# A change to a kernel

A Trainium2 kernel in raw Bass. Each change is traced through the code before it is run; then its result is given, and at the end why.

## The inputs

The reference program's inputs, by name, type and shape:

~~~text
x: float32 [4096, 128]
adj: float32 [4096, 4096]
L0_gnn_W1: float32 [64, 128]
L0_gnn_W2: float32 [64, 64]
L0_gnn_W3: float32 [64, 128]
L0_gnn_U1: float32 [2, 128, 128]
L0_gnn_U2: float32 [2, 128, 128]
L0_gnn_ln_g: float32 [128]
L0_gnn_ln_b: float32 [128]
~~~

## The kernel

This version passes the check below. Parts that the changes do not touch are left out, as marked.

~~~python
import math
from contextlib import ExitStack
import concourse.bass as bass
from concourse import mybir
FP32 = mybir.dt.float32
FP32R = mybir.dt.float32r
BF16 = mybir.dt.bfloat16
INT32 = mybir.dt.int32
ALU = mybir.AluOpType
ACT = mybir.ActivationFunctionType
AX = mybir.AxisListType
def gnn_kernel(
# ... lines 13 to 25 left out
):
    N, D = x.shape
    DA = w1.shape[0]
    STEPS = u1T.shape[1]
    P = 128
    T = N // P
    BI = adjT.shape[3]
    NB = N // BI
    TB = BI // P
    JT = N // P
    UNIT = 1024
    NU = N // UNIT
    UB = TB * NU
    MU = JT // 2
    CHUNK = 256
    CU = UNIT // CHUNK
    NC8 = NU * CU * 8
# ... lines 43 to 45 left out
    RING = 4
    JQ = JT // 8
    PARTS = JT // JQ
    assert JT == 2 * UB
    assert UB % 3 == 1 and NB % 3 == 2
# ... lines 51 to 53 left out
    assert (1 - TOP_P) / N > 2.0 ** -15.5
# ... lines 55 to 62 left out
    SWEEPS = 1 + -(-(N - P * PAIRS) // (P * (PAIRS - 1)))
    LIST = N + (PAIRS - 1) * P
    LAG1 = 3
    HALF = N // 2
# ... lines 67 to 69 left out
    with ctx:
        def sb(name, shape, dt=FP32):
            return ctx.enter_context(nc.sbuf_tensor(name, shape, dt))
        def pb(name, shape, dt=FP32):
            return ctx.enter_context(nc.psum_tensor(name, shape, dt))
        def sem(name):
            return ctx.enter_context(nc.semaphore(name))
        xa_dram = nc.dram_tensor("xa_dram", [N, D], FP32, kind="Internal").ap()
        list_dram = [nc.dram_tensor(f"list_dram{s}", [LIST, 2], INT32, kind="Internal").ap() for s in range(STEPS)]
        cut_dram = [nc.dram_tensor(f"cut_dram{s}", [N, 1], FP32, kind="Internal").ap() for s in range(STEPS)]
# ... lines 80 to 86 left out
        xaT = sb("xaT", [D, N])
        kA = sb("kA", [P, N], FP32R)
        kB = sb("kB", [DA + 2, N], FP32R)
        mq = sb("mq", [P, 2, 2, BI], FP32R)
        qA, qB = mq[:, 0, 0, :], mq[:, 0, 1, :]
        adj_in = sb("adj_in", [P, RING, JQ, BI])
# ... lines 93 to 109 left out
        before = sb("before", [P, P])
        ids = sb("ids", [P, T, 2], INT32)
        fresh = sb("fresh", [P, LIST // P * 2], INT32)
        cand = sb("cand", [P, 2, NC8])
# ... lines 114 to 120 left out
        umax = sb("umax", [P, T * NU])
        usum = sb("usum", [P, T * NU])
        ud = sb("ud", [P, UB])
        ue = sb("ue", [P, UB])
# ... lines 125 to 134 left out
        place = sb("place", [P, T], INT32)
# ... lines 136 to 167 left out
        hend = sb("hend", [P, 1])
        htarget2 = sb("htarget2", [P, 1])
        hlow = sb("hlow", [P, 1])
        h8 = sb("h8", [P, 1])
        hkept = sb("hkept", [P, 1])
        hnumber = sb("hnumber", [P, 1])
        hflag = sb("hflag", [P, 1])
        hflags = sb("hflags", [P, 1], INT32)
        hmid = sb("hmid", [P, 1])
        hlog = sb("hlog", [P, 1])
        hround = sb("hround", [P, 2])
        hcut = sb("hcut", [P, 1])
        hnorm = sb("hnorm", [P, 1])
        ends = sb("ends", [P, PAIRS])
        allowed = sb("allowed", [P, PAIRS])
        hq = sb("hq", [P, 2, P], FP32R)
        hqA, hqB = hq[:, 0, :], hq[:, 1, :]
        xgT = sb("xgT", [D, P])
        gids = sb("gids", [P, 2, 2], INT32)
        xgs = sb("xgs", [P, 2, D])
        hrefs = sb("hrefs", [P, 2])
        htops = sb("htops", [P, 2])
        hcuts = sb("hcuts", [P, 2])
        hnorms = sb("hnorms", [P, 2])
        hpart = sb("hpart", [P, 2])
        hrun = sb("hrun", [P, NEXT])
        hkeep = sb("hkeep", [P, NEXT])
        parts = sb("parts", [P, TB, 6])
        moments = sb("moments", [P, TB, 2])
        nmean = sb("nmean", [P, TB])
        offset = sb("offset", [P, TB])
# ... lines 199 to 204 stand in the diff
            return mq[rows, bass.ds(i % 2, 1), 1, :].rearrange("p o c -> p (o c)")
        rowexp = adj_in[:].rearrange("p (h r) a b -> p h (r a b)", h=2)
        natural = adj_in[:].rearrange("p (h r) a b -> p h (r a b)", h=2)
        flowT = z[:].rearrange("p t d -> p (t d)")
        NAT = N // 4
        NAT_LAG = 6
        ZT = TB // 2
        rest_in = ebuf[:, 0:N // UNIT, :].rearrange("p a b -> p (a b)").rearrange("p (k c e) -> p c k e", k=8, c=N // CHUNK)
        spare = xf[:].rearrange("p (a t) d -> p a (t d)", a=N // UNIT)
        part_rest = spare[:, 0:2, :].rearrange("p a b -> p (a b)")
        part_in = part_rest.rearrange("p (k c e) -> p c k e", k=8, c=HALF // CHUNK)
        def raw_unit(n):
            return ebuf[:, n % 3, :]
        def kept_unit(n):
            return (ebuf[:, 3, :], spare[:, 2, :], spare[:, 3, :])[n % 3]
        rest = ebuf[:, 0:N // UNIT, :].rearrange("p a b -> p (a b)")
        psL = [pb(f"psL{b}", [P, UNIT]) for b in range(3)]
        psO = pb("psO", [P, BI])
        psT = pb("psT", [P, TB, D])
        psQ = psT[:].rearrange("p t d -> p (t d)")
        psS = psQ
        z_pair = psT[:].rearrange("p (e w) d -> p e w d", w=2)
        loaded = sem("loaded")
        loaded_first = sem("loaded_first")
        ready = sem("ready")
        pool_c = sem("pool_c")
        met = sem("met")
        chain_p = sem("chain_p")
        w_ps, w_sb = sem("w_ps"), sem("w_sb")
        chain_v = sem("chain_v")
# ... lines 235 to 240 stand in the diff
            names += ["r_q_ps", "r_q_hi", "r_q_lo", "r_q_hi2", "r_q_lo2", "r_l_ps", "r_exp_done", "r_o_sb"]
            names += ["umax", "adj_used", "self_in"]
            names += ["st_rel", "st_prob", "st_half", "st_ehalf", "st_hard", "st_cut", "st_before", "st_tally", "st_place"]
            names += ["listed", "cut_out", "counted"]
            names += ["h_gid", "h_x", "h_ref", "h_xt", "h_xts", "h_q", "h_qhi", "h_qlo",
                      "h_flag", "h_flags", "h_mid", "h_log", "h_cut", "h_norm", "h_out"]
            names += ["m_q_ps", "m_q_hi", "m_q_lo", "m_o_sb"]
            names += ["norm_in", "cut_in", "cut_used", "masked", "mixed"]
            if s == 0:
                names += ["h_l", "h_exp", "h_done", "m_l_ps", "m_exp_done"]
# ... lines 251 to 257 stand in the diff
            if s == 0:
                signals["nat_in"] = [sem(f"nat_in_{k}") for k in range(2)]
            return signals
        S = [step_sems(s) for s in range(STEPS)]
        block = ctx.enter_context(nc.Block())
        LOADS_FIRST, LOADS = 5, 5
        def cols(i, w=BI):
            return bass.ds(i * w, w)
        def buffer(k, units):
            return 1 if k == units - 1 and units % 3 == 1 else k % 3
        def user_before(k, units):
            before = [b for b in range(-units, k) if buffer(b % units, units) == buffer(k, units)]
            return before[-1]
        def slot(k, units):
            return k * units // 16
        def sweep_slots():
            order = []
            for i in range(NB):
                for u in range(MU):
                    order.append(("mix", i * MU + u))
                    if i % 2 == 0 and i // 2 < PAIRS - 2 and PREP_LOGITS <= u < PREP_LOGITS + NU:
                        order.append(("tile", i // 2, u - PREP_LOGITS))
            order += [("tile", PAIRS - 2, n) for n in range(NU)]
            return {use: w for w, use in enumerate(order)}
        SLOT = sweep_slots()
        SW, AHEAD = len(SLOT), 2 * NU
        PT = PAIRS - 1
        def prepared_in(p):
            return p + 2 if p < PAIRS - 2 else PT + 1
        def tile_slot(c):
            return (1, 0, 1, 0, 0)[c]
        def sorted_views(s):
# ... lines 290 to 296 left out
        def _(sp):
# ... lines 298 to 303 left out
            for s in range(STEPS):
                sp.dma_start(list_dram[s].rearrange("(p t) c -> p (t c)", p=P), fresh[:]).then_inc(wiped, 16)
            for s in range(STEPS):
                g = S[s]
                def rank_loads(i, first):
                    for r in range(PARTS):
                        if not (first and r < RING):
                            sp.wait_ge(g["adj_used"], i * PARTS + r - RING + 1)
# ... lines 312 to 314 left out
                        sp.dma_start(adj_in[:, r % RING], adjT[i, :, r * JQ:(r + 1) * JQ, :]).then_inc(g["adj_in"][r % RING], 16)
# ... lines 316 to 364 left out
                else:
# ... lines 366 to 380 left out
                    with sp.Fori(0, sweeps) as r:
# ... lines 382 to 385 left out
                            result_store(r, i - 1)
                        result_store(r, NB - 2)
                        result_store(r, NB - 1)
                        sp.wait_ge(stored, r * (16 * NB) + 16 * NB + 16)
                        sp.sem_inc(met, 1)
        @block.gpsimd
        def _(pool):
            n = 0
            def link(ins):
                nonlocal n
                n += 1
                ins.then_inc(pool_c, 1)
                pool.wait_ge(pool_c, n)
            link(nc.gpsimd.memset(fresh[:], NONE))
            pool.sem_inc(ready, 1)
            link(nc.gpsimd.memset(ones[:], 1.0))
            link(nc.gpsimd.memset(ident[:], 0.0))
            link(nc.gpsimd.memset(xg[:], 0.0))
            link(nc.gpsimd.memset(href[:], 0.0))
            link(nc.gpsimd.memset(htop[:], 1.0))
            link(nc.gpsimd.memset(xgs[:], 0.0))
            link(nc.gpsimd.memset(hrefs[:], 0.0))
            link(nc.gpsimd.memset(htops[:], 1.0))
            for p in range(PAIRS):
                link(nc.gpsimd.memset(allowed[:, p:p + 1], (PT * P - 1) / 2 - P * (p + 1)))
            link(nc.gpsimd.affine_select(out=ident[:], in_=ident[:], compare_op=ALU.not_equal, fill=1.0,
                                         base=0, pattern=[[-1, P]], channel_multiplier=1))
            link(nc.gpsimd.affine_select(out=before[:], in_=ones[:], compare_op=ALU.is_gt, fill=0.0,
                                         base=0, pattern=[[1, P]], channel_multiplier=-1))
            link(nc.gpsimd.iota(ids[:, :, 0], pattern=[[P, T]], base=0, channel_multiplier=1))
            link(nc.gpsimd.iota(ids[:, :, 1], pattern=[[1, T]], base=0, channel_multiplier=T))
# ... lines 417 to 422 stand in the diff
                source = x if s == 0 else xa_dram
                if s == 0:
                    pool.wait_ge(wiped, 16 * STEPS)
                def add_self(i):
                    pool.wait_ge(g["adj_in"][i % RING], (i * (PARTS // RING) + i // RING) * 16 + 16)
                    pool.sem_inc(met, 1)
                    for t in range(TB):
                        square = adj_in[:, i % RING, t, t * P:(t + 1) * P]
                        last = nc.gpsimd.tensor_tensor(square, square, ident[:], ALU.add)
                        last.then_inc(g["self_in"], 1)
                def add_x(i, h):
                    pool.wait_ge(g["r_zo_sb"], 2 * i + h + 1)
                    pool.sem_inc(met, 1)
# ... lines 436 to 457 stand in the diff
                pool.wait_ge(g["counted"], 1)
                if s == 0:
                    tiles = pool.value_load(count[0:1, 0:1], min_val=1, max_val=T)
                    def gather(n):
                        pool.dma_start(gid[:], list_dram[s][bass.ds(n * P, P), :]).then_inc(g["h_gid"], 16)
                        pool.wait_ge(g["h_gid"], n * 16 + 16)
                        pool.sem_inc(met, 1)
                        for dst, src, at in ((xg, source, 0), (href, cut_dram[s], 0), (htop, top_dram[s], 1)):
                            if dst is href:
                                pool.wait_ge(g["cut_out"], 48 * NB)
                            nc.gpsimd.indirect_dma_start(
                                out=dst[:], out_offset=None, in_=src,
                                in_offset=bass.IndirectOffsetOnAxis(ap=gid[:, at:at + 1], axis=0),
                                bounds_check=N - 1, oob_is_err=False).then_inc(g["h_x"], 16)
                    gather(0)
                    with pool.Fori(0, tiles) as c:
                        pool.wait_ge(g["h_x"], c * 48 + 48)
                        pool.sem_inc(met, 1)
                        link(nc.gpsimd.tensor_copy(gid_out[:], gid[:]))
                        link(nc.gpsimd.tensor_copy(htop_out[:], htop[:]))
                        nc.gpsimd.tensor_copy(href_out[:], href[:]).then_inc(g["h_ref"], 1)
                        pool.wait_ge(g["h_ref"], c + 1)
                        pool.wait_ge(g["h_xt"], c + 1)
                        pool.wait_ge(g["h_exp"], c * NU + NU)
                        pool.sem_inc(met, 1)
                        gather(c + 1)
                        pool.wait_ge(g["h_cut"], c + 1)
                        pool.wait_ge(g["h_norm"], c + 1)
                        pool.wait_ge(g["h_x"], c * 48 + 96)
                        pool.sem_inc(met, 1)
                        nc.gpsimd.indirect_dma_start(
                            out=cut_dram[s], out_offset=bass.IndirectOffsetOnAxis(ap=gid_out[:, 0:1], axis=0),
                            in_=hcut[:], in_offset=None, bounds_check=N - 1, oob_is_err=False).then_inc(g["h_out"], 16)
                        nc.gpsimd.indirect_dma_start(
                            out=norm_dram[s], out_offset=bass.IndirectOffsetOnAxis(ap=gid_out[:, 1:2], axis=0),
                            in_=hnorm[:], in_offset=None, bounds_check=N - 1, oob_is_err=False).then_inc(g["h_out"], 16)
                        pool.wait_ge(g["h_out"], c * 32 + 32)
                    pool.sem_inc(g["h_done"], 1)
                else:
                    sweeps = pool.value_load(count[0:1, 0:1], min_val=1, max_val=SWEEPS)
                    def gather_tile(r, c):
# ... lines 499 to 501 left out
                        pool.dma_start(gids[:, st, :], list_dram[s][bass.ds(r * (PT * P) + c * P, P), :]).then_inc(g["h_gid"], 16)
                        pool.wait_ge(g["h_gid"], r * (PT * 16) + (c + 1) * 16)
                        pool.sem_inc(met, 1)
                        nc.gpsimd.indirect_dma_start(
                            out=xgs[:, st, :], out_offset=None, in_=source,
                            in_offset=bass.IndirectOffsetOnAxis(ap=gids[:, st, 0:1], axis=0),
                            bounds_check=N - 1, oob_is_err=False).then_inc(g["h_x"], 16)
                        pool.wait_ge(g["cut_out"], 64 * NB)
                        for dst, src in ((hrefs, ref_dram), (htops, top_dram[s])):
                            nc.gpsimd.indirect_dma_start(
                                out=dst[:, st:st + 1], out_offset=None, in_=src,
                                in_offset=bass.IndirectOffsetOnAxis(ap=gids[:, st, 1:2], axis=0),
                                bounds_check=N - 1, oob_is_err=False).then_inc(g["h_ref"], 16)
                    def tile_store(r, c):
# ... lines 516 to 519 left out
                        pool.sem_inc(met, 1)
                        nc.gpsimd.indirect_dma_start(
                            out=cut_dram[s], out_offset=bass.IndirectOffsetOnAxis(ap=gids[:, st, 0:1], axis=0),
                            in_=hcuts[:, st:st + 1], in_offset=None, bounds_check=N - 1, oob_is_err=False).then_inc(g["h_out"], 16)
                        nc.gpsimd.indirect_dma_start(
                            out=norm_dram[s], out_offset=bass.IndirectOffsetOnAxis(ap=gids[:, st, 1:2], axis=0),
                            in_=hnorms[:, st:st + 1], in_offset=None, bounds_check=N - 1, oob_is_err=False).then_inc(g["h_out"], 16)
# ... lines 527 to 535 left out
                    def add_rows(r, i):
                        pool.wait_ge(g["centred"], r * NB + i + 1)
                        pool.sem_inc(met, 1)
# ... lines 539 to 563 left out
        def _(pe):
# ... lines 565 to 568 left out
            for s in range(STEPS):
# ... lines 570 to 609 left out
                def rank_block(i, prev, more, turn):
                    def adj_with(k):
                        counts = (0,) + (2,) * 8 + (3, 3) + (2,) * 5
                        assert len(counts) == UB and sum(counts) == JT
                        return range(sum(counts[:k]), sum(counts[:k + 1]))
                    def adj_part(j):
                        r = j // JQ
                        if j % JQ == 0:
                            pe.wait_ge(g["adj_in"][r % RING], (i * (PARTS // RING) + r // RING) * 16 + 16)
                            if r == i:
                                pe.wait_ge(g["self_in"], (i + 1) * TB)
                        last = nc.tensor.matmul(psO[:], fs[:, j, :], adj_in[:, r % RING, j % JQ, :],
# ... lines 622 to 627 left out
                    for t in range(TB):
                        if t == TB - 1:
                            pe.wait_ge(g["r_q_lo2"], i + 1)
                        for u in range(NU):
                            k = t * NU + u
                            if k == UB - 2 and more:
# ... lines 634 to 636 left out
                            if not (prev is None and k < 3):
                                pe.wait_ge(g["r_exp_done"], i * UB + k - 2)
# ... lines 639 to 645 left out
                            if prev is not None:
                                if k == slot(2, UB):
                                    pe.wait_ge(g["r_q_lo2"], i + 1)
                                if s == 0 and k == slot(4, UB):
                                    to_rows(prev)
                                if s > 0 and k == slot(3, UB):
                                    z_terms(prev, 0)
                                if s > 0 and k == slot(8, UB):
                                    z_terms(prev, 1)
                                if k == slot(12, UB):
# ... lines 656 to 758 left out
                else:
# ... lines 760 to 766 left out
                    def tile_logits(r, c, n, bank):
# ... lines 768 to 774 left out
                        last.then_inc(g["slot_full"], 1)
# ... lines 776 to 778 left out
                    def slot_free(r, w):
                        pe.wait_ge(g["slot_read"], r * SW + AHEAD + max(w - 2, 0))
                    def mix_q(r, i):
                        nc.tensor.matmul(psQ, wq[:], xaT[:, cols(i)], start=True, stop=True).then_inc(g["m_q_ps"], 1)
                    def mix_logits(r, i, u):
# ... lines 784 to 791 left out
                        last.then_inc(g["slot_full"], 1)
# ... lines 793 to 807 left out
                    def sweep_block(r, i):
# ... lines 809 to 811 left out
                        for u in range(MU):
# ... lines 813 to 821 left out
                            if u == 5 and i > 0:
                                if i % 2 == 1 and p < PT:
                                    pe.wait_ge(g["h_read"], r * PT + p + 2)
# ... lines 825 to 838 left out
                    for n in range(NU):
                        if n >= 3:
                            pe.wait_ge(g["slot_read"], n - 2)
# ... lines 842 to 844 left out
                    for n in range(NU):
                        pe.wait_ge(g["slot_read"], NU + n - 2)
                        tile_logits(0, 1, n, (NU + n) % 3)
                    tile_flag(0, 0)
                    with pe.Fori(0, sweeps) as r:
                        pe.wait_ge(g["h_qlo"], r * PT + 2)
                        pe.wait_ge(g["h_read"], r * PT + 1)
# ... lines 852 to 865 left out
        def _(act):
# ... lines 867 to 869 left out
            for s in range(STEPS):
# ... lines 871 to 912 left out
                def rank_block(i, prev, more, turn):
                    for t in range(TB):
                        for u in range(NU):
                            k = t * NU + u
                            if prev is not None and k == slot(4, UB):
                                stats_prob(prev)
                            act.wait_ge(g["umax"], i * UB + k + 1)
                            ps = psL[(turn + k) % 3]
                            nc.scalar.activation(ps[:], ps[:], ACT.Exp, bias=umax[:, bass.ds(i * UB + k, 1)],
                                                 scale=1.0, accum_out=usum[:, bass.ds(i * UB + k, 1)]).then_inc(g["r_exp_done"], 1)
                            if k == UB - 4 and more:
                                q_hi(g["r_q_ps"], g["r_q_hi"], i + 1, 0, TB - 1)
                            if k == UB - 2:
                                rank_o_copy(i)
                            if k == UB - 1 and more:
                                q_hi(g["r_q_ps"], g["r_q_hi2"], i + 1, TB - 1, TB)
                            if prev is not None:
                                if k == slot(5, UB):
                                    if s == 0:
                                        rows_copy(prev)
                                if s > 0 and k in (slot(3, UB), slot(8, UB)):
                                    other_copy(prev, 0 if k == slot(3, UB) else 1)
                                if k == slot(10, UB):
# ... lines 936 to 999 left out
                else:
# ... lines 1001 to 1007 left out
                    def tile_exp(r, c, n, bank, ready_at):
                        if n == 0:
                            act.wait_ge(g["h_ref"], r * (PT * 32) + (c + 1) * 32)
                        act.wait_ge(g["slot_full"], ready_at)
                        st = tile_slot(c)
                        nc.scalar.activation(rowexp[:, st, n * UNIT:(n + 1) * UNIT], psL[bank][:], ACT.Exp,
                                             bias=hrefs[:, st:st + 1], scale=1.0,
                                             accum_out=hsum[:, st, n:n + 1]).then_inc(g["slot_read"], 1)
# ... lines 1016 to 1022 left out
                    def mix_exp(r, n):
                        w = SLOT["mix", n]
                        act.wait_ge(g["slot_full"], r * SW + AHEAD + w + 1)
                        if n >= 3:
                            act.wait_ge(g["masked"], r * (NB * MU) + n - 2)
                        nc.scalar.activation(raw_unit(n), psL[w % 3][:], ACT.Exp).then_inc(g["slot_read"], 1)
# ... lines 1029 to 1083 left out
        def _(dve):
            linked = [0]
            sorting = [0]
            stepped = [0]
            def fresh_chain():
                dve.sem_clear(chain_v)
                linked[0] = 0
            def link(ins):
                linked[0] += 1
                ins.then_inc(chain_v, 1)
                dve.wait_ge(chain_v, linked[0])
            def arrived(sem_, value):
                dve.wait_ge(sem_, value)
                dve.sem_inc(chain_v, 1)
                linked[0] += 1
            v = nc.vector
            fresh_chain()
            dve.sem_inc(stored, 16)
# ... lines 1102 to 1111 left out
            for s in range(STEPS):
# ... lines 1113 to 1115 left out
                SORTS = 2 * TOP // 8
                WIDE = WIDES[s]
                WU = UNIT // WIDE
                W8 = NU * WU * 8
                for u in range(NU):
                    c = slice(u * UNIT, (u + 1) * UNIT)
                    dve.wait_ge(g["k_act"], u + 1)
                    v.tensor_tensor(kA[DA:P, c], psL[u % 3][DA:P, :], kA[DA:P, c].bitcast(FP32),
                                    ALU.subtract).then_inc(g["k_dve"], 1)
                def bc(ap, n):
                    return ap.unsqueeze(2).to_broadcast([P, TB, n])
                def q_lo(hi, lo, i, first, last):
                    dve.wait_ge(hi, i + 1)
                    c = slice(first * P, last * P)
                    v.tensor_tensor(qB[0:DA, c], psQ[0:DA, c], qA[0:DA, c].bitcast(FP32), ALU.subtract).then_inc(lo, 1)
                STEPS_REL, STEPS_CUT, STEPS_PLACE = 4, 20, 10
                def stats_step(i, n):
                    if stepped[0] > 0:
                        dve.wait_ge(stats_v, stepped[0])
                    stepped[0] += 1
                    if n < STEPS_REL:
                        ins = rel_step(i, n)
                    elif n < STEPS_REL + STEPS_CUT:
                        ins = cut_step(i, n - STEPS_REL)
                    else:
                        ins = place_step(i, n - STEPS_REL - STEPS_CUT)
                    ins.then_inc(stats_v, 1)
                def stats_over():
                    dve.wait_ge(stats_v, stepped[0])
                def rel_step(i, n):
                    if n == 0:
                        return v.tensor_copy(mx[:], top[:, :, 0])
# ... lines 1148 to 1153 stand in the diff
                    return v.tensor_tensor(c8r[:], c8[:], mx[:], ALU.subtract)
                def cut_step(i, n):
                    if n == 0:
                        dve.sem_inc(g["st_rel"], 1)
                        dve.wait_ge(g["st_prob"], i + 1)
                        return v.scalar_tensor_tensor(out=ue[:], in0=usum[:, bass.ds(i * UB, UB)], scalar=TOP_P, in1=ue[:],
                                                      op0=ALU.mult, op1=ALU.mult)
                    if n == 1:
                        return v.tensor_reduce(target[:], ue[:].rearrange("p (t u) -> p t u", u=NU), AX.X, ALU.add)
                    if n == 2:
                        return v.tensor_tensor_scan(cum[:].rearrange("p t k -> p (t k)"),
                                                    restart[:].rearrange("p t k -> p (t k)"),
                                                    prob[:].rearrange("p t k -> p (t k)"), 0.0, ALU.mult, ALU.add)
                    if n == 3:
                        return v.tensor_tensor(cum[:], cum[:], prob[:], ALU.subtract)
                    if n == 4:
                        return v.tensor_tensor(keep[:], cum[:], bc(target[:], TOP), ALU.is_lt)
                    if n == 5:
                        return v.tensor_copy(hard[:], keep[:, :, TOP - 1])
                    if n == 6:
                        return v.tensor_tensor(cum[:], rel[:], keep[:], ALU.mult)
                    if n == 7:
                        return v.tensor_reduce(low[:], cum[:], AX.X, ALU.min)
                    if n == 8:
                        return v.tensor_tensor(s4[:], c8r[:], low[:], ALU.is_ge)
                    if n == 9:
                        return v.tensor_tensor(top_rel[:], low[:], c8r[:], ALU.max)
                    if n == 10:
                        return v.tensor_tensor(hard[:], hard[:], s4[:], ALU.max)
                    if n == 11:
                        dve.sem_inc(g["st_hard"], 1)
                        return v.scalar_tensor_tensor(out=cum[:], in0=keep[:], scalar=LOWEST, in1=rel[:],
# ... lines 1186 to 1200 left out
                    dve.sem_inc(g["st_half"], 1)
# ... lines 1202 to 1209 left out
                def place_step(i, n):
                    if n == 0:
                        dve.wait_ge(g["st_ehalf"], i + 1)
                        return v.scalar_tensor_tensor(out=half[:], in0=hard[:], scalar=-1.0, in1=half[:], op0=ALU.add, op1=ALU.mult)
                    if n == 1:
                        return v.tensor_tensor(ncut[:, bass.ds(i * TB, TB)], half[:], mx[:], ALU.subtract)
                    if n == 2:
                        return v.tensor_tensor(norm[:, bass.ds(i * TB, TB)], ehalf[:], kept[:], ALU.mult)
                    if n == 3:
                        dve.sem_inc(g["st_cut"], 1)
                        dve.wait_ge(g["st_before"], i + 1)
                        return v.tensor_copy(tally[:], psS[:, 0:2 * TB])
                    if n == 4:
                        dve.sem_inc(g["st_tally"], 1)
                        return v.tensor_tensor_scan(s4[:], restart[:, 0, 1:1 + TB], tally[:, TB:2 * TB], base[:, 0:1], ALU.mult, ALU.add)
                    if n == 5:
                        return v.tensor_copy(base[:], s4[:, TB - 1:TB])
                    if n == 6:
                        return v.tensor_tensor(s4[:], s4[:], tally[:, TB:2 * TB], ALU.subtract)
                    if n == 7:
                        return v.tensor_tensor(s4[:], tally[:, 0:TB], s4[:], ALU.add)
                    if n == 8:
                        return v.scalar_tensor_tensor(out=s4[:], in0=hard[:], scalar=-float(NONE), in1=s4[:], op0=ALU.mult, op1=ALU.add)
                    return v.tensor_scalar(place[:, bass.ds(i * TB, TB)], s4[:], float(NONE), None, ALU.add)
                def stats_with(m):
                    m_first, m_place = NU * CU, 12 * CU
                    if m < m_first:
                        return range(0)
                    if m < m_place:
                        m = m - m_first
                        return range(STEPS_REL + min(STEPS_CUT, 3 * m // 4), STEPS_REL + min(STEPS_CUT, 3 * (m + 1) // 4))
# ... lines 1241 to 1250 stand in the diff
                        ins = v.max(top[:, t, 4 * n - 4:4 * n + 4], c)
                    else:
                        ins = v.match_replace(c, top[:, t, 4 * n - 8:4 * n], c, LOWEST)
                    sorting[0] += 1
                    ins.then_inc(sorted_v, 1)
                def sort_over():
                    dve.wait_ge(sorted_v, sorting[0])
                def rank_block(i, prev, more, turn):
                    fresh_chain()
                    dve.sem_clear(sorted_v)
                    dve.sem_clear(stats_v)
                    sorting[0] = 0
                    stepped[0] = 0
                    for t in range(TB):
                        for u in range(NU):
                            k = t * NU + u
                            arrived(g["r_l_ps"], i * UB + k + 1)
                            at = u * WU * 8
                            def unit_max():
                                dve.wait_ge(chain_v, linked[0])
                                v.tensor_reduce(umax[:, bass.ds(i * UB + k, 1)],
                                                cand[:, t % 2, at:at + WU * 8].rearrange("p (c e) -> p c e", e=8)[:, :, 0],
                                                AX.X, ALU.max, negate=True).then_inc(g["umax"], 1)
                            for c in range(CU):
                                if c < WU:
                                    last = v.max(cand[:, t % 2, at + c * 8:at + c * 8 + 8],
                                                 psL[(turn + k) % 3][:, c * WIDE:(c + 1) * WIDE])
                                if c == WU - 1:
                                    linked[0] += 1
                                    last.then_inc(chain_v, 1)
                                if c == WU:
                                    unit_max()
# ... lines 1283 to 1294 stand in the diff
                                sort_over()
                                if t == 0 and prev is not None:
                                    for n in range(STEPS_REL):
                                        stats_step(prev, n)
                                    stats_over()
                            if prev is not None and k == UB - 3:
                                stats_over()
                                if s > 0 and prev % 2 == 1:
                                    v.tensor_copy(ends[:, prev // 2:prev // 2 + 1], base[:])
                                dve.sem_inc(g["st_place"], 1)
                            if k == UB - 3 and more:
                                q_lo(g["r_q_hi"], g["r_q_lo"], i + 1, 0, TB - 1)
                            if k == 0 and prev is not None:
                                q_lo(g["r_q_hi2"], g["r_q_lo2"], i, TB - 1, TB)
                link(v.memset(qB[DA:DA + 2, :].bitcast(FP32), 0.0))
                q_lo(g["r_q_hi"], g["r_q_lo"], 0, 0, TB - 1)
                q_lo(g["r_q_hi2"], g["r_q_lo2"], 0, TB - 1, TB)
# ... lines 1312 to 1318 stand in the diff
                for n in range(STEPS_REL + STEPS_CUT + STEPS_PLACE):
                    stats_step(NB - 1, n)
                stats_over()
                dve.sem_inc(g["st_place"], 1)
                if s == 0:
                    link(v.tensor_scalar(s4[:, 0:1], base[:], 0.5 * P - 0.5, 1.0 / P, ALU.add, ALU.mult))
                    link(v.tensor_scalar(count[:], s4[:, 0:1], 1.0, None, ALU.max))
                    link(v.memset(base[:], 0.0))
                else:
                    link(v.tensor_copy(ends[:, PAIRS - 1:PAIRS], base[:]))
                    link(v.tensor_tensor(ends[:], ends[:], allowed[:], ALU.add))
                    link(v.tensor_reduce(s4[:, 0:1], ends[:], AX.X, ALU.max))
                    link(v.tensor_scalar(s4[:, 0:1], s4[:, 0:1], 1.0 / (PT * P), 1.0, ALU.mult, ALU.add))
                    link(v.tensor_scalar(count[:], s4[:, 0:1], 1.0, None, ALU.max))
                dve.sem_inc(g["counted"], 1)
                if s == 0:
                    tiles = dve.value_load(count[0:1, 0:1], min_val=1, max_val=T)
                    def prepare(n):
                        dve.wait_ge(g["h_qhi"], n + 1)
                        v.tensor_tensor(qB[0:DA, 0:P], psQ[0:DA, 0:P], qA[0:DA, 0:P].bitcast(FP32), ALU.subtract).then_inc(g["h_qlo"], 1)
                    largest, running, is_kept = top_sb[:, 0:NEXT], cum_keep[:, 0, 0:NEXT], cum_keep[:, 1, 0:NEXT]
                    factor = [math.exp(SPAN / 2 ** k) for k in range(FINE + 1)]
                    def above(weights, out):
                        link(v.scalar_tensor_tensor(out=out, in0=weights, scalar=htry[:], in1=weights,
                                                    op0=ALU.is_ge, op1=ALU.mult, accum_out=habove[:]))
                    def below(weights, out):
                        link(v.scalar_tensor_tensor(out=out, in0=weights, scalar=htry[:], in1=weights,
                                                    op0=ALU.is_lt, op1=ALU.mult, accum_out=hrest[:]))
                    def bisect(weights, out, target, k, last):
                        above(weights, out)
                        up = factor[k] if last else factor[k + 1]
                        link(v.tensor_scalar(hstep[:], habove[:], target[:], up - up / factor[k], ALU.is_ge, ALU.mult))
# ... lines 1351 to 1392 left out
                    with dve.Fori(0, tiles) as c:
                        fresh_chain()
                        turn = c % 2
                        weights = rowexp[:, bass.ds(turn, 1), 0:N].rearrange("p o a -> p (o a)")
# ... lines 1397 to 1416 left out
                        for b in range(N // CHUNK):
                            last = v.max(cand[:, 0, b * 8:b * 8 + 8], rest_in[:, b, :, :])
# ... lines 1419 to 1421 left out
                        link(v.tensor_reduce(h8[:], cand[:, 0, :].rearrange("p (c e) -> p c e", e=8)[:, :, 7], AX.X, ALU.max))
                        for r in range(NEXT // 8):
                            link(v.max(largest[:, 8 * r:8 * r + 8], cand[:, 0, :]))
                            if r < NEXT // 8 - 1:
                                link(v.match_replace(cand[:, 0, :], largest[:, 8 * r:8 * r + 8], cand[:, 0, :], 0.0))
# ... lines 1427 to 1440 left out
                        v.scalar_tensor_tensor(out=hflag[:], in0=hnumber[:], scalar=float(N), in1=hflag[:],
# ... lines 1442 to 1455 left out
                        dve.sem_inc(g["h_mid"], 1)
                        link(v.reciprocal(hkept[:], hkept[:]))
                        link(v.tensor_tensor(hnorm[:], hmid[:], hkept[:], ALU.mult))
                        dve.sem_inc(g["h_norm"], 1)
                    def cut_rows(i):
# ... lines 1461 to 1464 left out
                        dve.sem_inc(g["cut_used"], 1)
                    def mix_q_lo(i):
# ... lines 1467 to 1469 left out
                        dve.sem_inc(g["m_q_lo"], 1)
                    def attend_y(i):
# ... lines 1472 to 1474 left out
                        dve.sem_inc(g["m_y_sb"], 1)
# ... lines 1476 to 1519 left out
                else:
# ... lines 1521 to 1526 left out
                    def tile_begin(r, c, exps_at):
                        st = tile_slot(c)
                        arrived(g["slot_read"], exps_at)
# ... lines 1530 to 1586 left out
                    def part_largest(h):
                        for b in range(HALF // CHUNK):
                            at = (h * (HALF // CHUNK) + b) * 8
                            last = v.max(cand[:, 0, at:at + 8], part_in[:, b, :, :])
                        link(last)
                    def tile_sort():
# ... lines 1593 to 1596 left out
                        link(v.tensor_reduce(h8[:], cand[:, 0, :].rearrange("p (c e) -> p c e", e=8)[:, :, 7], AX.X, ALU.max))
                    def sort_round(n):
                        link(v.max(largest[:, 8 * n:8 * n + 8], cand[:, 0, :]))
                        if n < NEXT // 8 - 1:
                            link(v.match_replace(cand[:, 0, :], largest[:, 8 * n:8 * n + 8], cand[:, 0, :], 0.0))
                    def tile_threshold():
# ... lines 1603 to 1616 left out
                        link(v.scalar_tensor_tensor(out=hflag[:], in0=hnumber[:], scalar=float(N), in1=hflag[:],
                                                    op0=ALU.is_lt, op1=ALU.mult))
                        dve.sem_inc(g["h_flag"], 1)
# ... lines 1620 to 1625 left out
                    def tile_settle(r, c):
# ... lines 1627 to 1629 left out
                        dve.sem_inc(g["h_read"], 1)
# ... lines 1631 to 1645 left out
                        dve.sem_inc(g["h_mid"], 1)
                        link(v.reciprocal(hkept[:], hkept[:]))
                        link(v.tensor_tensor(hnorms[:, st:st + 1], hmid[:], hkept[:], ALU.mult))
                        dve.sem_inc(g["h_norm"], 1)
# ... lines 1650 to 1652 left out
                    def cut_rows(r, i):
# ... lines 1654 to 1659 left out
                        dve.sem_inc(g["cut_used"], 1)
                        dve.sem_inc(g["m_q_lo"], 1)
                    def mask(r, n):
                        dve.wait_ge(g["slot_read"], r * SW + AHEAD + SLOT["mix", n] + 1)
# ... lines 1664 to 1676 left out
                    def z_add(r, i):
                        arrived(g["m_z_ps"], r * NB + i + 1)
                        link(v.tensor_tensor(t2[:], psT[:], bc(norm[:, i * TB:(i + 1) * TB], D), ALU.mult))
                        dve.sem_inc(g["m_z_add"], 1)
# ... lines 1681 to 1788 left out
~~~

## The check

Each version is built for the chip and then run in the instruction-level simulator with its race detector on. The run must end, and the outputs must be finite and agree with the reference within bounds. A version can fail by a data race, a semaphore race, a deadlock, NaN or inf, wrong values, a read of memory that it has not written, or a refusal by the build. The simulator fills memory that was never written with NaN and refuses most reads of bytes that still belong to an earlier tile.

## Change 1, to the kernel above

~~~diff
--- before.py
+++ after.py
@@ -199,6 +199,8 @@
         var = sb("var", [P, TB])
         rstd = sb("rstd", [P, TB])
         power = sb("power", [P, TB])
+        pairs = sb("pairs", [P, 2])
+        minus = sb("minus", [P, 1])
         def mqA(i):
             return mq[:, bass.ds(i % 2, 1), 0, :].rearrange("p o c -> p (o c)")
         def mqB(i, rows):
@@ -235,6 +237,7 @@
         stats_v = sem("stats_v")
         sorted_v = sem("sorted_v")
         wiped = sem("wiped")
+        paired = sem("paired")
         stored = sem("stored")
         def step_sems(s):
             names = ["k_ps", "k_act", "k_dve"]
@@ -251,7 +254,7 @@
                 names += ["r_n_ps", "r_n_sb", "m_n_ps", "m_y_sb", "m_yt_ps", "m_yt_sb", "xa_out"]
                 names += ["sum_act", "sum_dve", "xf_scaled"]
             else:
-                names += ["slot_full", "slot_read", "h_read"]
+                names += ["slot_full", "slot_read", "h_read", "topped"]
                 names += ["r_z_ps", "r_zo_sb", "r_zx_sb", "r_z_sb", "m_z_ps", "m_z_add", "var_sb", "rstd_sb", "centred", "normed", "res_sb"]
             signals = {name: sem(f"{name}{s}") for name in names}
             signals["adj_in"] = [sem(f"adj_in{s}_{k}") for k in range(RING)]
@@ -417,6 +420,7 @@
             link(nc.gpsimd.iota(sign[DA:DA + 2, :], pattern=[[0, 1]], base=1, channel_multiplier=-2,
                                 allow_small_or_imprecise_dtypes=True))
             link(nc.gpsimd.memset(power[:], -0.5))
+            link(nc.gpsimd.memset(minus[:], -1.0))
             pool.sem_inc(ready, 1)
             for s in range(STEPS):
                 g = S[s]
@@ -436,22 +440,53 @@
                     rows = slice(i * TB + h * ZT, i * TB + (h + 1) * ZT)
                     nc.gpsimd.tensor_tensor(t2[:, 0:ZT, :], t2[:, 0:ZT, :], xn[:, rows, :], ALU.add).then_inc(g["r_zx_sb"], 1)
                 assert JQ == TB and PARTS == NB
+                def list_row(t):
+                    nc.gpsimd.indirect_dma_start(
+                        out=list_dram[s], out_offset=bass.IndirectOffsetOnAxis(ap=place[:, t:t + 1], axis=0),
+                        in_=ids[:, t, :], in_offset=None,
+                        bounds_check=N - 1, oob_is_err=False).then_inc(g["listed"], 16)
+                def unit_max(i, k):
+                    pool.wait_ge(g["topped"], i * UB + k + 1)
+                    pool.sem_inc(met, 1)
+                    u = k % NU
+                    tops = cand[:, k // NU % 2, u * CU * 8:(u + 1) * CU * 8].rearrange("p (c e) -> p c e", e=8)[:, :, 0]
+                    nc.gpsimd.tensor_tensor(pairs[:], tops[:, 0:2], tops[:, 2:4], ALU.max).then_inc(paired, 1)
+                    pool.wait_ge(paired, i * UB + k + 1)
+                    nc.gpsimd.scalar_tensor_tensor(out=umax[:, i * UB + k:i * UB + k + 1], in0=pairs[:, 0:1], scalar=pairs[:, 1:2],
+                                                   in1=minus[:], op0=ALU.max, op1=ALU.mult).then_inc(g["umax"], 1)
                 add_self(0)
-                for i in range(NB):
-                    if i < RING - 1:
-                        add_self(i + 1)
-                    if s > 0:
-                        add_x(i, 0)
-                    if RING - 1 <= i < NB - 1:
-                        add_self(i + 1)
-                    if s > 0:
-                        add_x(i, 1)
-                    pool.wait_ge(g["st_place"], i + 1)
-                    for t in range(i * TB, (i + 1) * TB):
-                        nc.gpsimd.indirect_dma_start(
-                            out=list_dram[s], out_offset=bass.IndirectOffsetOnAxis(ap=place[:, t:t + 1], axis=0),
-                            in_=ids[:, t, :], in_offset=None,
-                            bounds_check=N - 1, oob_is_err=False).then_inc(g["listed"], 16)
+                if s == 0:
+                    for i in range(NB):
+                        if i < NB - 1:
+                            add_self(i + 1)
+                        pool.wait_ge(g["st_place"], i + 1)
+                        for t in range(i * TB, (i + 1) * TB):
+                            list_row(t)
+                else:
+                    for i in range(NB):
+                        for k in range(UB):
+                            unit_max(i, k)
+                            at = i * UB + k
+                            if at % (UB + 2) == UB and 0 < at // (UB + 2) + 1 < NB:
+                                add_self(at // (UB + 2) + 1)
+                            if i > 0 and k == 4:
+                                add_x(i - 1, 0)
+                            if i > 0 and k == 9:
+                                add_x(i - 1, 1)
+                            if i > 0 and k == UB - 2:
+                                pool.wait_ge(g["st_place"], i)
+                                list_row((i - 1) * TB)
+                            if i > 0 and k == UB - 1:
+                                list_row((i - 1) * TB + 1)
+                            if i > 1 and k < 2:
+                                list_row((i - 2) * TB + 2 + k)
+                    for k in range(2):
+                        list_row((NB - 2) * TB + 2 + k)
+                    pool.wait_ge(g["st_place"], NB)
+                    for t in range((NB - 1) * TB, NB * TB):
+                        list_row(t)
+                    add_x(NB - 1, 0)
+                    add_x(NB - 1, 1)
                 pool.wait_ge(g["listed"], 16 * T)
                 if s > 0:
                     pool.wait_ge(S[s - 1]["xa_out"], 16 * NB)
@@ -1148,6 +1183,8 @@
                     if n == 1:
                         return v.tensor_tensor(rel[:], top[:], bc(mx[:], TOP), ALU.subtract)
                     if n == 2:
+                        if s > 0:
+                            dve.wait_ge(g["umax"], (i + 1) * UB)
                         return v.scalar_tensor_tensor(out=ud[:].rearrange("p (t u) -> p t u", u=NU),
                                                       in0=umax[:, bass.ds(i * UB, UB)].rearrange("p (t u) -> p t u", u=NU),
                                                       scalar=-1.0, in1=bc(mx[:], NU), op0=ALU.mult, op1=ALU.subtract)
@@ -1241,10 +1278,12 @@
                     m = m - m_place
                     return range(STEPS_REL + STEPS_CUT + min(STEPS_PLACE, 3 * m // 2),
                                  STEPS_REL + STEPS_CUT + min(STEPS_PLACE, 3 * (m + 1) // 2))
-                def sort_step(t, n):
+                def sort_step(t, n, maxed):
                     c = cand[:, t % 2, 0:W8]
                     if n > 0:
                         dve.wait_ge(sorted_v, sorting[0])
+                    if n == 2 and s > 0:
+                        dve.wait_ge(g["umax"], maxed)
                     if n == 0:
                         ins = v.tensor_reduce(c8[:, t:t + 1], c.rearrange("p (c e) -> p c e", e=8)[:, :, 7], AX.X, ALU.max)
                     elif n % 2 == 1:
@@ -1283,12 +1322,13 @@
                                 if prev is not None or t > 0:
                                     m = u * CU + c
                                     for n in range(m * SORTS // (NU * CU), (m + 1) * SORTS // (NU * CU)):
-                                        sort_step((t - 1) % TB, n)
+                                        sort_step((t - 1) % TB, n, i * UB + t * NU)
                                 if prev is not None:
                                     for n in stats_with(k * CU + c):
                                         stats_step(prev, n)
                             if WU == CU:
-                                unit_max()
+                                dve.wait_ge(chain_v, linked[0])
+                                dve.sem_inc(g["topped"], 1)
                             if s > 0 and prev is not None and k in (slot(5, UB), slot(10, UB)):
                                 z_rows(prev, 0 if k == slot(5, UB) else 1)
                             if u == NU - 1:
@@ -1312,7 +1352,7 @@
                 for i in range(NB):
                     rank_block(i, i - 1 if i > 0 else None, i < NB - 1, i % 3)
                 for n in range(SORTS):
-                    sort_step(TB - 1, n)
+                    sort_step(TB - 1, n, NB * UB)
                 sort_over()
                 dve.sem_clear(stats_v)
                 stepped[0] = 0
~~~

### Trace

**Step 1. Hunks in order.**
- New SBUF `pairs` [P,2], `minus` [P,1].
- New global semaphore `paired`.
- New semaphore `topped`, for s > 0 only.
- A Pool memset of `minus` to -1, linked, before the second `ready`.
- Pool body: `list_row` and `unit_max` appear; s == 0 gets a plain loop, s > 0 a unit loop that interleaves `unit_max`, `add_self`, `add_x` and list stores.
- `rel_step` n == 2 waits `umax` for s > 0.
- `sort_step` gains `maxed`, with a wait at n == 2 for s > 0.
- For `WU == CU`, the DVE `unit_max()` becomes a `chain_v` wait plus `dve.sem_inc(g["topped"], 1)`.
- The trailing sort passes `NB * UB`.

**Step 2. Constants.** `counts` has 1+8+2+5 = 16 entries summing to 32, so UB = 16, JT = T = 32 and N = 4096. Then NU = 4, TB = 4, BI = 512, NB = 8, PARTS = 8, JQ = 4 and CU = 4. `S[s - 1]["xa_out"]` exists only for step 0, so STEPS is 2 and s > 0 means s = 1. Hence `paired`, though global, counts 1 to 128 once, matching `i * UB + k + 1`.

**Step 3. Which step takes `WU == CU`?** `WIDES` is left out. With WU = 4 at s = 1 and WU < 4 at s = 0, `topped` exists exactly where it is used, and step 0 keeps `if c == WU: unit_max()`. The opposite assignment would fail at once, but no printed line shows it. The new `topped` placement agrees with the first reading.

**Step 4. The new data path.** DVE writes `cand[:, t % 2, at + c * 8 ...]` with four `v.max`; the last, at c = 3, increments `chain_v`. `dve.wait_ge(chain_v, linked[0])` then precedes `topped`. VectorE's queue is strict FIFO, so does the last max's completion cover the earlier three? The removed reduce already needed all four results behind the same wait.

Pool waits `topped >= i*16+k+1`. For k = 5 it reads tile 1, u = 1, columns 32 to 63, viewed [P,4,8], element 0 of each: the four maxima. `pairs` holds max(t0,t2) and max(t1,t3); the second op gives max times -1, the old negated maximum. Shapes [P,2] and [P,1] agree, all operands are SBUF, and no Pool operand is PSUM.

Pool's `scalar_tensor_tensor` is new on that engine; the Trainium skill does not list it as forbidden there, nor as supported. This remains a small build risk. `minus` is written by a linked memset on Pool before any read.

**Step 5. Pool neighbours.** `pool.wait_ge(paired, ...)` closes the read of `pairs` after its write. Can the next unit's write of `pairs` overtake the previous unit's read? Inside a tile, `topped` for k+1 does not depend on `umax` for k, so no semaphore closes it. GpSimd is FIFO per Q7 core, each core owns its 16 partitions, and it starts an instruction only after finishing its share of the former. Same partitions, hence read before write. The skill's stale-read warning concerns partitions written by another core, which does not occur here. Whether the detector demands a semaphore here cannot be shown; this is the residual doubt.

**Step 6. Reuse of `cand`.** Pool's reads must end before `match_replace` (n = 2 is the first writer) and before the max of tile t+2. In tile t, `sort_step((t - 1) % TB, n, i * UB + t * NU)` waits for every unit of tile t-1. At i = 1, t = 0 it waits 16: all of block 0. At i = 3, t = 2 it waits 56: units up to k = 7. The last sort waits 128. The next max into that half comes a tile later, after `sort_over()`. This needs SORTS ≥ 3; TOP's value is left out.

**Step 7. Readers of `umax`.** ACT still waits `i * UB + k + 1`, and its in-place exp over `psL` follows Pool, which follows `topped`, which follows DVE's reads. DVE's `rel_step` n = 2 now waits `(i + 1) * UB`: 16 for block 0, 128 for block 7. Columns differ per block, so no value is overwritten within the step. Each `umax` value is reached by increments from one engine only.

**Step 8. `add_self` timing.** `at % 18 == 16` gives at = 16, 34, 52, 70, 88, 106, 124 for j = 1 to 7: all seven. PE first needs block i's self part at j = 4i, by the counts at k = 3, 5, 7, 9, 10, 12, 14 for i = 1 to 7. Pool does it at k = 0, 2, 4, 6, 8, 10, 12 of the same block. Could Pool's load wait depend on PE passing that point? For i = 7, linear load 63 needs `adj_used` 60, block 7 part 3, consumed at k = 8. For i = 5, load 45 needs 42, part 1, at k = 4. For i = 1, load 9 needs 6, inside block 0. No cycle.

**Step 9. `add_x` timing.** PE runs `z_terms(prev, 0)` at k = 3 and ACT `other_copy` at k = 3; Pool adds after unit 4; DVE's `z_rows` is at k = 5, after `topped` 5. The second half runs at 8, 8, 9, 10. When Pool blocks at 4, it needs only exp 3, already enabled by its own unit 3. DVE's sort waits at k = 8 and 12 need Pool through 7 and 11, whose extras need PE, ACT and DVE work no later than those points. No cycle appears.

**Step 10. List stores.** Rows 0 and 1 of block i-1 go at k = 14, 15 after `st_place >= i`, which DVE raises at k = 13. Rows 2 and 3 of block i-2 go at k = 0, 1. The tail sends block 6 rows 2 and 3, then block 7: 32 stores in all, so `listed` reaches 16*T. The first of block 7 waits `st_place` 8.

The tail now does the lists before `add_x(7, ·)`. DVE's printed stream from the last rank block to `counted` has no wait on `r_zx_sb`, so Pool's `st_place` wait can be met. The PE and ACT tails are left out.

**Step 11. Step 0 and room.** The s == 0 loop runs `add_self(i + 1)` for i = 0 to 6, then the same stores: the former order. SBUF grows by 12 bytes per partition before padding; the total cannot be formed. Printed semaphores number below the 256 on the core, of which some are reserved, after two more.

**Step 12. Weighing.** No certain fault was found. The riskiest new access is DVE's `match_replace` over `cand` while Pool may read it, closed by `dve.wait_ge(g["umax"], maxed)`. Behind it stand the semaphore-free reuse of `pairs` on Pool and the new Pool instruction. A pass is forecast.

Verdict before the run: it passes the check (chance of passing: 77 in 100).

### Result

The version was refused by the build.

~~~text
AssertionError: tensor_tensor on nc.gpsimd: max with in0 dt.float32, in1 dt.float32 and out dt.float32 has no Pool-engine datapath: with a floating-point out the Pool engine runs only pow, or add, subtract and mult on floating-point inputs (neuron-cc: NCC_IBIR766 "the Pool engine only supports pow/add/subtract/mult for float TensorTensor", or NCC_IXCG966 / NCC_IXCG083 when in0 is a 32- or 64-bit integer); use nc.vector.tensor_tensor
  line 1826, in kernel: gnn_kernel(nc, *args, result)
  line 394, in gnn_kernel: @block.gpsimd
  line 468, in _: unit_max(i, k)
  line 453, in unit_max: nc.gpsimd.tensor_tensor(pairs[:], tops[:, 0:2], tops[:, 2:4], ALU.max).then_inc(paired, 1)
~~~

## Trying a fix

The message refuses line 453, the first `tensor_tensor` of `unit_max`: its `ALU.max` has float32 inputs and output, and for a floating-point out a `tensor_tensor` on Pool runs only pow, add, subtract and mult. The change brought in that line when it moved the unit maximum from DVE to Pool. The build stops there, before `scalar_tensor_tensor`, which also asks Pool for max; no printed line shows that form allowed. Step 4 doubted only the latter instruction.

A repair must form the maximum on Pool from the allowed operations: a+b+|a-b| is twice max(a,b), with |d| as (d*d) to the power 0.5. Two levels give four times the maximum; -0.25 then gives the negated value. The suggested `nc.vector` would undo the move. The other printed Pool `tensor_tensor` calls add.

~~~diff
--- before.py
+++ after.py
@@ -202,4 +202,6 @@
         pairs = sb("pairs", [P, 2])
         minus = sb("minus", [P, 1])
+        spread = sb("spread", [P, 2])
+        halves = sb("halves", [P, 2])
         def mqA(i):
             return mq[:, bass.ds(i % 2, 1), 0, :].rearrange("p o c -> p (o c)")
@@ -421,5 +423,6 @@
                                 allow_small_or_imprecise_dtypes=True))
             link(nc.gpsimd.memset(power[:], -0.5))
-            link(nc.gpsimd.memset(minus[:], -1.0))
+            link(nc.gpsimd.memset(minus[:], -0.25))
+            link(nc.gpsimd.memset(halves[:], 0.5))
             pool.sem_inc(ready, 1)
             for s in range(STEPS):
@@ -451,8 +454,23 @@
                     u = k % NU
                     tops = cand[:, k // NU % 2, u * CU * 8:(u + 1) * CU * 8].rearrange("p (c e) -> p c e", e=8)[:, :, 0]
-                    nc.gpsimd.tensor_tensor(pairs[:], tops[:, 0:2], tops[:, 2:4], ALU.max).then_inc(paired, 1)
-                    pool.wait_ge(paired, i * UB + k + 1)
-                    nc.gpsimd.scalar_tensor_tensor(out=umax[:, i * UB + k:i * UB + k + 1], in0=pairs[:, 0:1], scalar=pairs[:, 1:2],
-                                                   in1=minus[:], op0=ALU.max, op1=ALU.mult).then_inc(g["umax"], 1)
+                    joined = k * 10
+                    def join(out, a, b, op):
+                        nonlocal joined
+                        joined += 1
+                        nc.gpsimd.tensor_tensor(out, a, b, op).then_inc(paired, 1)
+                        pool.wait_ge(paired, joined)
+                    one, two, gap = pairs[:, 0:1], pairs[:, 1:2], spread[:, 0:1]
+                    join(pairs[:], tops[:, 0:2], tops[:, 2:4], ALU.add)
+                    join(spread[:], tops[:, 0:2], tops[:, 2:4], ALU.subtract)
+                    join(spread[:], spread[:], spread[:], ALU.mult)
+                    join(spread[:], spread[:], halves[:], ALU.pow)
+                    join(pairs[:], pairs[:], spread[:], ALU.add)
+                    join(gap, one, two, ALU.subtract)
+                    join(gap, gap, gap, ALU.mult)
+                    join(gap, gap, halves[:, 0:1], ALU.pow)
+                    join(gap, gap, one, ALU.add)
+                    join(gap, gap, two, ALU.add)
+                    nc.gpsimd.tensor_tensor(umax[:, i * UB + k:i * UB + k + 1], gap, minus[:], ALU.mult).then_inc(g["umax"], 1)
+                    pool.wait_ge(g["umax"], i * UB + k + 1)
                 add_self(0)
                 if s == 0:
@@ -465,4 +483,5 @@
                 else:
                     for i in range(NB):
+                        pool.sem_clear(paired)
                         for k in range(UB):
                             unit_max(i, k)
~~~

Every operation in `unit_max` is now one the message allows. Ten waited increments per unit bring `paired` to 160 per block before the next clear; waiting on `umax` also closes reuse of `spread`. Two new buffers add 16 bytes per partition before padding. Rounding moves the shift slightly, but `usum` and `ud` use the same stored value. Remaining risks are SBUF space, the clear on Pool, an unprinted exact use of `umax`, and the change's new event order. Chance of passing: 72 in 100.

The patched version passed the check.

The run confirms that the build accepts `unit_max` without max, and that order and values pass; the patched version was not run on a chip. The patch cures the fault and keeps the move. It gives up the exact maximum for a rounded one, by eleven Pool instructions instead of two. "must form the maximum on Pool from the allowed operations" is too strong: the message limits `tensor_tensor` alone. No run tested the `umax` wait or `sem_clear` separately.

## Why change 1 failed

The rule comes from the build's message: which ALU operations Pool has for a `tensor_tensor` depends on the dtypes, and float max is not among them. Before the change these lines were protected by their engine: the same maximum was `v.tensor_reduce` on VectorE. The assertion fires while `unit_max` is traced for step 1, before any program exists. Whether the `scalar_tensor_tensor` line would also have been refused was not run.

On a chip. The build refuses this version, so no program exists and nothing reaches a chip.

The trace in hindsight. Step 4 went wrong. It checked shapes and memory ("all operands are SBUF, and no Pool operand is PSUM") but assumed that `tensor_tensor` with `ALU.max` exists on Pool. Its only build doubt was aimed at `scalar_tensor_tensor`, the next Pool compute instruction after the refused one.

The printed code gave a warning, not a proof: the Pool `tensor_tensor` calls in `add_self` and `add_x` both use `ALU.add`, and no printed Pool line of the passing kernel takes a float max.

Step 5 closed the reuse of `pairs` by the map of core to partition and FIFO order, then left a doubt. These operands start at partition 0 and cover the same partitions, so a reordering across cores does not arise. Whether the detector would have objected was not run: the patched version makes Pool wait for each unit's `umax` before the next unit writes. Step 12 named "the new Pool instruction", by Step 4 the `scalar_tensor_tensor`, and did not list the refused `tensor_tensor` max.

To carry over. When arithmetic moves from VectorE to Pool, check each instruction together with its ALU operation and dtypes: a float32 `tensor_tensor` max is refused on Pool, while add, subtract, mult and pow were accepted here.
